# Cross-attention masking moved from an additive score bias on the tensor engine to a multiply of the exponentials on the Vector and Pool engines

A Trainium2 kernel in raw Bass, reviewed for correctness before it was run.

## The reference

~~~python
import numpy as np
import jax
import jax.numpy as jnp
def _softmax(x, axis=-1):
    return jax.nn.softmax(x, axis=axis)
def _gelu(x):
    return jax.nn.gelu(x, approximate=True)
def _silu(x):
    return jax.nn.silu(x)
def _sigmoid(x):
    return jax.nn.sigmoid(x)
def _layernorm(x, axis=-1, eps=1e-05):
    m = jnp.mean(x, axis=axis, keepdims=True)
    v = jnp.var(x, axis=axis, keepdims=True)
    return (x - m) / jnp.sqrt(v + eps)
def _scatter_add(tgt, idx, src, axis=0):
    return tgt.at[idx].add(src)
def _segment_sum(src, seg, n):
    return jax.ops.segment_sum(src, seg, n)
kernel_name = 'mk_decoder_postln_d1_seqx_r4_8301c0'
def setup_inputs(seed: int=0):
    np.random.seed(seed)
    _w = jnp.asarray
    def _rec_inputs():
        import jax
        import jax.numpy as jnp
        _rk = jax.random.key(seed)
        x = -0.0002928 + 1 * jax.random.normal(jax.random.fold_in(_rk, 1), (2, 1024, 256), jnp.float32)
        _lenS = 1024 - jax.random.randint(jax.random.fold_in(_rk, 7), (2,), 0, max(1, 1024 // 4) + 1, jnp.int32)
        _lenS2 = 77 - jax.random.randint(jax.random.fold_in(_rk, 8), (2,), 0, max(1, 77 // 4) + 1, jnp.int32)
        _ctx_1024P = jax.random.normal(jax.random.fold_in(_rk, 11), (2, 16, 256), jnp.float32)
        _ctx_1024c = jax.random.dirichlet(jax.random.fold_in(_rk, 511), 0.3 * jnp.ones((16,), jnp.float32), (2, 77))
        _ctx_1024t = jnp.einsum('bsk,bkd->bsd', _ctx_1024c, _ctx_1024P)
        _ctx_1024t = _ctx_1024t * jax.lax.rsqrt(jnp.mean(jnp.square(_ctx_1024t)) + 1e-12) * 0.953939
        ctx_1024 = -1.39393e-06 + 0.999914 * (_ctx_1024t + 0.3 * jax.random.normal(jax.random.fold_in(_rk, 611), (2, 77, 256), jnp.float32))
        _validS = jnp.arange(1024)[None, :] < _lenS[:, None]
        _validS2 = jnp.arange(77)[None, :] < _lenS2[:, None]
        _causal = jnp.tril(jnp.ones((1024, 1024), dtype=bool))
        mask_SxS2_bf1 = jnp.ones((1024, 77), dtype=bool)
        return (x, ctx_1024, mask_SxS2_bf1)
    x, ctx_1024, mask_SxS2_bf1 = _rec_inputs()
    def _L0_attn_setup():
        import jax, jax.numpy as jnp
        import numpy as np
        N_HEAD = 16
        ROPE_BASE = 10000.0
        def _rotate_half(t):
            d = t.shape[-1] // 2
            return jnp.concatenate([-t[..., d:], t[..., :d]], axis=-1)
        def _rope_cos_sin(T, D, dtype):
            half = D // 2
            theta = 1.0 / ROPE_BASE ** (jnp.arange(half, dtype=dtype) / half)
            pos = jnp.arange(T, dtype=dtype)
            freqs = pos[:, None] * theta[None, :]
            cos = jnp.repeat(jnp.cos(freqs), 2, axis=-1)
            sin = jnp.repeat(jnp.sin(freqs), 2, axis=-1)
            return (cos, sin)
        key = jax.random.key(seed)
        k1, k2, k3 = jax.random.split(key, 3)
        B, T, C = (2, 512, 256)
        x = jax.random.normal(k1, (B, T, C), dtype=jnp.float32)
        w_qkv = jax.random.normal(k2, (C, 3 * C), dtype=jnp.float32) * C ** (-0.5)
        w_proj = jax.random.normal(k3, (C, C), dtype=jnp.float32) * C ** (-0.5)
        return {'x': x, 'w_qkv': w_qkv, 'w_proj': w_proj}
    _L0_attn_all = _L0_attn_setup()
    _L0_attn_in = {k: v for k, v in _L0_attn_all.items() if k in ('w_qkv', 'w_proj')}
    del _L0_attn_all
    def _L0_xattn_setup():
        import jax, jax.numpy as jnp
        import numpy as np
        D_MODEL = 256
        NUM_HEADS = 16
        HEAD_DIM = D_MODEL // NUM_HEADS
        BATCH = 2
        SEQ = 512
        key = jax.random.key(seed)
        ks = jax.random.split(key, 12)
        s = 1.0 / np.sqrt(D_MODEL)
        inp = {'pre_query': jax.random.normal(ks[0], (BATCH, SEQ, D_MODEL), jnp.float32), 'pre_key': jax.random.normal(ks[1], (BATCH, SEQ, D_MODEL), jnp.float32), 'pre_value': jax.random.normal(ks[2], (BATCH, SEQ, D_MODEL), jnp.float32), 'mask': jnp.ones((SEQ, SEQ), dtype=bool), 'Wq': jax.random.normal(ks[3], (D_MODEL, D_MODEL), jnp.float32) * s, 'bq': jax.random.normal(ks[4], (D_MODEL,), jnp.float32) * s, 'Wk': jax.random.normal(ks[5], (D_MODEL, D_MODEL), jnp.float32) * s, 'bk': jax.random.normal(ks[6], (D_MODEL,), jnp.float32) * s, 'Wv': jax.random.normal(ks[7], (D_MODEL, D_MODEL), jnp.float32) * s, 'bv': jax.random.normal(ks[8], (D_MODEL,), jnp.float32) * s, 'Wo': jax.random.normal(ks[9], (D_MODEL, D_MODEL), jnp.float32) * s, 'bo': jax.random.normal(ks[10], (D_MODEL,), jnp.float32) * s}
        return inp
    _L0_xattn_all = _L0_xattn_setup()
    _L0_xattn_in = {k: v for k, v in _L0_xattn_all.items() if k in ('Wq', 'bq', 'Wk', 'bk', 'Wv', 'bv', 'Wo', 'bo')}
    del _L0_xattn_all
    def _L0_ffn_setup():
        import jax, jax.numpy as jnp
        import numpy as np
        D_IN, D_HID = (256, 1024)
        def _ternary(key, shape):
            return jax.random.randint(key, shape, -1, 2).astype(jnp.float32)
        def _tlin(x, w, s):
            return jnp.einsum('bsi,oi->bso', x, w) * s
        key = jax.random.key(seed)
        ks = jax.random.split(key, 12)
        inv = lambda fan: 1.0 / np.sqrt(fan).astype(np.float32)
        return {'x': jax.random.normal(ks[0], (4, 512, D_IN), dtype=jnp.float32), 'w1_w': _ternary(ks[1], (D_HID, D_IN)), 'w1_s': jax.random.uniform(ks[2], (D_HID,), dtype=jnp.float32) * inv(D_IN), 'w2_w': _ternary(ks[3], (D_HID, D_IN)), 'w2_s': jax.random.uniform(ks[4], (D_HID,), dtype=jnp.float32) * inv(D_IN), 'h1_w': _ternary(ks[5], (D_HID, D_HID)), 'h1_s': jax.random.uniform(ks[6], (D_HID,), dtype=jnp.float32) * inv(D_HID), 'h2_w': _ternary(ks[7], (D_HID, D_HID)), 'h2_s': jax.random.uniform(ks[8], (D_HID,), dtype=jnp.float32) * inv(D_HID), 'w3_w': _ternary(ks[9], (D_IN, D_HID)), 'w3_s': jax.random.uniform(ks[10], (D_IN,), dtype=jnp.float32) * inv(D_HID)}
    _L0_ffn_all = _L0_ffn_setup()
    _L0_ffn_in = {k: v for k, v in _L0_ffn_all.items() if k in ('w1_w', 'w1_s', 'w2_w', 'w2_s', 'h1_w', 'h1_s', 'h2_w', 'h2_s', 'w3_w', 'w3_s')}
    del _L0_ffn_all
    return {'x': x, 'ctx_1024': ctx_1024, 'mask_SxS2_bf1': mask_SxS2_bf1, 'L0_attn_w_qkv': _L0_attn_in['w_qkv'], 'L0_attn_w_proj': _L0_attn_in['w_proj'], 'L0_xattn_Wq': _L0_xattn_in['Wq'], 'L0_xattn_bq': _L0_xattn_in['bq'], 'L0_xattn_Wk': _L0_xattn_in['Wk'], 'L0_xattn_bk': _L0_xattn_in['bk'], 'L0_xattn_Wv': _L0_xattn_in['Wv'], 'L0_xattn_bv': _L0_xattn_in['bv'], 'L0_xattn_Wo': _L0_xattn_in['Wo'], 'L0_xattn_bo': _L0_xattn_in['bo'], 'L0_ffn_w1_w': _L0_ffn_in['w1_w'], 'L0_ffn_w1_s': _L0_ffn_in['w1_s'], 'L0_ffn_w2_w': _L0_ffn_in['w2_w'], 'L0_ffn_w2_s': _L0_ffn_in['w2_s'], 'L0_ffn_h1_w': _L0_ffn_in['h1_w'], 'L0_ffn_h1_s': _L0_ffn_in['h1_s'], 'L0_ffn_h2_w': _L0_ffn_in['h2_w'], 'L0_ffn_h2_s': _L0_ffn_in['h2_s'], 'L0_ffn_w3_w': _L0_ffn_in['w3_w'], 'L0_ffn_w3_s': _L0_ffn_in['w3_s']}
def reference(x, ctx_1024, mask_SxS2_bf1, L0_attn_w_qkv, L0_attn_w_proj, L0_xattn_Wq, L0_xattn_bq, L0_xattn_Wk, L0_xattn_bk, L0_xattn_Wv, L0_xattn_bv, L0_xattn_Wo, L0_xattn_bo, L0_ffn_w1_w, L0_ffn_w1_s, L0_ffn_w2_w, L0_ffn_w2_s, L0_ffn_h1_w, L0_ffn_h1_s, L0_ffn_h2_w, L0_ffn_h2_s, L0_ffn_w3_w, L0_ffn_w3_s):
    import jax
    import jax.numpy as jnp
    def _L0_attn_ref(x, w_qkv, w_proj):
        import jax, jax.numpy as jnp
        import numpy as np
        N_HEAD = 16
        ROPE_BASE = 10000.0
        def _rotate_half(t):
            d = t.shape[-1] // 2
            return jnp.concatenate([-t[..., d:], t[..., :d]], axis=-1)
        def _rope_cos_sin(T, D, dtype):
            half = D // 2
            theta = 1.0 / ROPE_BASE ** (jnp.arange(half, dtype=dtype) / half)
            pos = jnp.arange(T, dtype=dtype)
            freqs = pos[:, None] * theta[None, :]
            cos = jnp.repeat(jnp.cos(freqs), 2, axis=-1)
            sin = jnp.repeat(jnp.sin(freqs), 2, axis=-1)
            return (cos, sin)
        B, T, C = x.shape
        H = N_HEAD
        D = C // H
        scale = D ** (-0.5)
        qkv = x @ w_qkv
        q, k, v = jnp.split(qkv, 3, axis=-1)
        to_heads = lambda t: t.reshape(B, T, H, D).transpose(0, 2, 1, 3)
        q, k, v = (to_heads(q), to_heads(k), to_heads(v))
        cos, sin = _rope_cos_sin(T, D, x.dtype)
        q = q * cos + _rotate_half(q) * sin
        k = k * cos + _rotate_half(k) * sin
        att = jnp.einsum('bhtd,bhsd->bhts', q, k) * scale
        causal = jnp.tril(jnp.ones((T, T), dtype=bool))
        att = jnp.where(causal, att, jnp.finfo(att.dtype).min)
        att = jax.nn.softmax(att, axis=-1)
        y = jnp.einsum('bhts,bhsd->bhtd', att, v)
        y = y.transpose(0, 2, 1, 3).reshape(B, T, C)
        return y @ w_proj
    def _L0_xattn_ref(pre_query, pre_key, pre_value, mask, Wq, bq, Wk, bk, Wv, bv, Wo, bo):
        import jax, jax.numpy as jnp
        import numpy as np
        D_MODEL = 256
        NUM_HEADS = 16
        HEAD_DIM = D_MODEL // NUM_HEADS
        BATCH = 2
        SEQ = 512
        b = pre_query.shape[0]
        q = (pre_query @ Wq.T + bq).reshape(b, -1, NUM_HEADS, HEAD_DIM)
        k = (pre_key @ Wk.T + bk).reshape(b, -1, NUM_HEADS, HEAD_DIM)
        v = (pre_value @ Wv.T + bv).reshape(b, -1, NUM_HEADS, HEAD_DIM)
        scores = jnp.einsum('blhd,bLhd->bhlL', q, k) / jnp.sqrt(jnp.float32(HEAD_DIM))
        scores = jnp.where(mask, scores, jnp.float32(-jnp.inf))
        attn = jax.nn.softmax(scores, axis=-1)
        out = jnp.einsum('bhlL,bLhd->blhd', attn, v).reshape(b, -1, D_MODEL)
        return out @ Wo.T + bo
    def _L0_ffn_ref(x, w1_w, w1_s, w2_w, w2_s, h1_w, h1_s, h2_w, h2_s, w3_w, w3_s):
        import jax, jax.numpy as jnp
        import numpy as np
        D_IN, D_HID = (256, 1024)
        def _ternary(key, shape):
            return jax.random.randint(key, shape, -1, 2).astype(jnp.float32)
        def _tlin(x, w, s):
            return jnp.einsum('bsi,oi->bso', x, w) * s
        h = jax.nn.silu(_tlin(x, w1_w, w1_s)) * _tlin(x, w2_w, w2_s)
        h = jax.nn.gelu(_tlin(h, h1_w, h1_s), approximate=False)
        h = jax.nn.gelu(_tlin(h, h2_w, h2_s), approximate=False)
        return _tlin(h, w3_w, w3_s)
    x = _layernorm(x + _L0_attn_ref(x, L0_attn_w_qkv, L0_attn_w_proj), axis=-1)
    x = _layernorm(x + _L0_xattn_ref(x, ctx_1024, ctx_1024, mask_SxS2_bf1, L0_xattn_Wq, L0_xattn_bq, L0_xattn_Wk, L0_xattn_bk, L0_xattn_Wv, L0_xattn_bv, L0_xattn_Wo, L0_xattn_bo), axis=-1)
    x = _layernorm(x + _L0_ffn_ref(x, L0_ffn_w1_w, L0_ffn_w1_s, L0_ffn_w2_w, L0_ffn_w2_s, L0_ffn_h1_w, L0_ffn_h1_s, L0_ffn_h2_w, L0_ffn_h2_s, L0_ffn_w3_w, L0_ffn_w3_s), axis=-1)
    return x
_drawn_inputs = setup_inputs
def setup_inputs(seed=0):
    import zlib
    import numpy as np
    out = dict(_drawn_inputs(seed))
    spreads = {}
    factors = {'L0_xattn_bq': 4.145,
     'L0_xattn_bk': 8.0,
     'L0_ffn_w1_w': 8.0,
     'L0_ffn_w1_s': 8.0,
     'L0_ffn_w2_w': 8.0,
     'L0_ffn_w2_s': 8.0,
     'L0_ffn_h1_w': 8.0,
     'L0_ffn_h1_s': 8.0,
     'L0_ffn_h2_w': 8.0,
     'L0_ffn_h2_s': 8.0,
     'L0_ffn_w3_w': 8.0,
     'L0_ffn_w3_s': 8.0}
    for name, (base, spread) in spreads.items():
        noise = np.random.default_rng([zlib.crc32(name.encode()), seed]).standard_normal(out[name].shape)
        drawn = base * np.exp(spread * noise) if base else spread * noise
        out[name] = jnp.asarray(drawn.astype(out[name].dtype))
    for name, factor in factors.items():
        out[name] = (out[name] * factor).astype(out[name].dtype)
    return out
~~~

## The kernel before

This version passed the check below.

Parts that the change does not touch are left out, as marked.

~~~python
from contextlib import ExitStack
import numpy as np
import concourse.bass as bass
from concourse import mybir
F32 = mybir.dt.float32
F32R = mybir.dt.float32r
BF16 = mybir.dt.bfloat16
U8 = mybir.dt.uint8
U32 = mybir.dt.uint32
I32 = mybir.dt.int32
ALU = mybir.AluOpType
ACT = mybir.ActivationFunctionType
AXX = mybir.AxisListType.X
P = 128
BATCH, T, D, H, HID, CTX = 2, 1024, 256, 16, 1024, 77
DH = D // H
NT = T // P
KD = D // P
KH = HID // P
NP = H // 2
NG = H // 4
SLOT = 64
MROW = 3 * DH
VW = DH + 1
VROW = H * VW + 16
CP = CTX + 1
CHUNK = 512
NC = T // CHUNK
SCALE = DH ** -0.5
EPS = 1e-5
NEG = -3.0e38
QKBUF = 5
FW = [KD * HID, KD * HID, KH * HID, KH * HID, KH * D]
FO = [sum(FW[:i]) for i in range(6)]
PIECES = 32
PW = FO[5] // PIECES
LOWBITS = 0xFFF
UNITS = [(hh, qt, half) for qt in range(NT) for half in range(1 + qt // 4) for hh in (1, 0)]
NU = len(UNITS)
STEPS = [(g, c, kb) for g in range(NG) for c in ((1, 0) if g < NG - 1 else (0, 1)) for kb in range(4 * c + 4)]
LAST = len(STEPS)
NS = LAST // NG
CHUNKS = [(g, c) for g, c, kb in STEPS if kb == 0]
CHUNK_END = [1 + max(s for s in range(LAST) if STEPS[s][:2] == gc) for gc in CHUNKS]
# ... lines 45 to 58 left out
FIRST_STEP = stage_step(0)
FINAL_STEP = y_step(2 * NG - 1)
SHARED = 6
# ... lines 62 to 66 left out
ROUNDS = []
for _s in range(FIRST_STEP, FINAL_STEP + 1):
# ... lines 69 to 71 left out
    if _s == 0:
        EARLY = len(ROUNDS)
ROUND_AT = {r: n for n, r in enumerate(ROUNDS)}
XSTAGE, XTURN, XMAX, XROWS = 8, 7, 6, 5
XLAST = NC * NG
XROUNDS = []
for _s in range(-XSTAGE, XLAST + 2):
# ... lines 79 to 81 left out
    if _s == 0:
        XEARLY = len(XROUNDS)
XROUND_AT = {r: n for n, r in enumerate(XROUNDS)}
XUNITS = [(0, 3), (3, 3), (6, 2)]
XSHARED = 3 * XMAX
XNORM = NG + 2
FFN_STEP = XNORM + NT // 2 + 3
FFN_BANKS = 6
# ... lines 90 to 103 left out
def decoder_layer(nc, a):
    with ExitStack() as ctx:
        def sb(name, shape, dt):
            return ctx.enter_context(nc.sbuf_tensor(name, shape, dt))
        ffn_w = sb("ffn_w", [P, FO[5]], F32)
        w_qkv = sb("w_qkv", [P, KD, 3 * D], F32)
        w_proj = sb("w_proj", [P, KD, D], F32)
        w_q = sb("w_q", [P, KD, D], F32)
        w_o = sb("w_o", [P, KD, D], F32)
        bias_q = sb("bias_q", [P, D], F32)
        bias_k = sb("bias_k", [P, D], F32)
        bias_v = sb("bias_v", [P, D], F32)
        bias_o = sb("bias_o", [P, D], F32)
        scale_w3 = sb("scale_w3", [P, D], F32)
        scales = sb("scales", [P, 4, KH], F32)
        cos_t = sb("cos_t", [P, NT, DH], F32)
        sin_t = sb("sin_t", [P, NT, DH], F32)
        ident = sb("ident", [P, P], F32)
        ident_bf = sb("ident_bf", [P, P], BF16)
        causal_bf = sb("causal_bf", [P, P], BF16)
        ones = sb("ones", [P, 1], F32)
        minus_half = sb("minus_half", [P, 1], F32)
        xmask_bias = sb("xmask_bias", [P, NT, CP], BF16)
        xmask_bias_t = sb("xmask_bias_t", [P, T], BF16)
        kx_t = sb("kx_t", [P, NP, 2 * CP], F32R)
        vx = sb("vx", [P, VROW], F32)
        tok = sb("tok", [P, NT, D], F32)
        low_bits = sb("low_bits", [P, PW], U32)
        low_max = sb("low_max", [P, 1], F32)
        low_any = sb("low_any", [1, 1], I32)
        max_raw = sb("max_raw", [P, 2, 2, 2, NT], F32)
        max_split = sb("max_split", [P, 2, 2, 2, NT], F32R)
        max_rows = sb("max_rows", [32, 2, P], F32R)
        recip = sb("recip", [P, 16], F32)
        stats = sb("stats", [P, 2, 6], F32)
        mean_var = sb("mean_var", [P, 2, 2], F32)
        var_eps = sb("var_eps", [P, 2, 1], F32)
        rstd = sb("rstd", [P, 2, 1], F32)
        arena = (nc.sbuf_base + 31) // 32 * 32
        def at(name, shape, dt, offset):
            return nc.alloc_sbuf_tensor_at(name, shape, dt, offset=arena + offset)
        O_V, O_QK, O_STAGE, O_T = 0, 9216, 25600, 33792
        O_P = O_T + QKBUF * 8192
        O_Y = O_P + 16384
# ... lines 148 to 154 left out
        x_t = at("x_t", [P, KD, T], F32, O_T + 8192 * (QKBUF - 1))
        prob = [at(f"prob{i}", [P, CHUNK], F32, O_P + 2048 * i) for i in range(8)]
        y_sb = at("y_sb", [P, CHUNK], F32, O_Y)
        rope_a = [at(f"rope_a{i}", [P, CHUNK], F32, O_P + 2048 * i) for i in range(2)]
        rope_b = [at(f"rope_b{i}", [P, CHUNK], F32, O_P + 4096 + 2048 * i) for i in range(2)]
        w_kv = at("w_kv", [P, 2, KD, D], F32, O_P + 8192)
        ctx_t = at("ctx_t", [P, KD, CTX], F32, O_P + 12288)
        kx_tok = at("kx_tok", [P, NP, 2, DH], F32, O_P + 13312)
        y_t = [at(f"y_t{i}", [P, KD, P], F32, O_T + 4 * 8192 + 1024 * i) for i in range(2)]
        x1_t = [at(f"x1_t{i}", [P, KD, P], F32, O_T + 4 * 8192 + 2048 + 1024 * i) for i in range(2)]
        resid = [at(f"resid{i}", [P, D], F32, O_T + 4 * 8192 + 4096 + 1024 * i) for i in range(2)]
        qx_t = [at(f"qx_t{i}", [P, T], F32R, O_T + 4096 * i if i < 6 else O_QK + 8192 + 4096 * (i - 6)) for i in range(NP)]
        xmask_u8 = at("xmask_u8", [P, NT, CTX], U8, O_T)
        xmask_t_u8 = at("xmask_t_u8", [CTX, T], U8, O_T + 4096)
        x_hl = [at(f"x_{n}", [P, KD, T], F32R, 8192 * i) for i, n in enumerate(("hi", "lo"))]
        hid = [[at(f"hid{b}_{n}", [P, KH, CHUNK], F32R, 25600 + 32768 * b + 16384 * i)
                for i, n in enumerate(("hi", "lo"))] for b in range(2)]
        act_raw = [at(f"act_raw{i}", [P, CHUNK], F32, 16384 + 2048 * i) for i in range(3)]
        silu_sb = at("silu_sb", [P, CHUNK], F32, 22528)
        resid_f = [at(f"resid_f{i}", [P, D], F32, O_Y + 1024 * i) for i in range(2)]
        bank = [ctx.enter_context(nc.psum_tensor(f"bank{i}", [P, CHUNK], F32)) for i in range(8)]
        def sem(name):
            return ctx.enter_context(nc.semaphore(name))
        w_in, mask_in, ffn_scratch_in, ffn_in = sem("w_in"), sem("mask_in"), sem("ffn_scratch_in"), sem("ffn_in")
        qkv_in = sem("qkv_in")
        set_pool, set_dve = sem("set_pool"), sem("set_dve")
        names = """next_in x_in filled qk_mm v_mm rope_mul rope_add v_evac
            ctx_mm ctx_add ctx_stage ctx_lo ctx_turn ctx_evac
            stage_hi stage_lo round_mm turn_evac rows_evac rows_in0 rows_in1 y_norm
            max_mm max_red max_op score_mm exp_done select_done av_done y_evac
            check_op flag_mm flag_set
            yt_mm yt_evac proj_mm ln_add ln_stats ln_aggr ln_eps ln_rstd ln_done xt_mm xt_evac
            q_mm q_add bo_add x_lo
            xstage_hi xstage_lo xround_mm xturn_evac xrows_evac xrows_in0 xrows_in1 xy_norm
            xmax_mm xmax_red xmax_op xscore_mm xexp_done xav_done xy_evac
            ffn_mm ffn_act ffn_gate act_hi act_lo ffn_out out_done""".split()
        S = {n: sem(n) for n in names}
        first, last = S[names[0]].num, S[names[-1]].num
        assert last - first == len(names) - 1
        def load_sequence(sp, b, arrived):
            sp.dma_start(x_t[:], a["x_t"][bass.ds(b, 1)].rearrange("o (k p) t -> p (o k) t", p=P)).then_inc(arrived, 16)
            sp.dma_start(ctx_t[:], a["ctx_t"][bass.ds(b, 1)].rearrange("o (k p) t -> p (o k) t", p=P)).then_inc(arrived, 16)
            for i, n in enumerate(("w_k", "w_v")):
                sp.dma_start(w_kv[:, i], a[n].rearrange("(k p) n -> p k n", p=P)).then_inc(arrived, 16)
        with nc.Block() as block:
            @block.sync
            def _(sp):
                sp.dma_start(xmask_u8[:], a["mask"].rearrange("(t p) k -> p t k", p=P)).then_inc(mask_in, 16)
                sp.dma_start(xmask_t_u8[:], a["mask_t"]).then_inc(mask_in, 16)
                load_sequence(sp, 0, qkv_in)
                sp.dma_start(w_qkv[:], a["w_qkv"].rearrange("(k p) n -> p k n", p=P)).then_inc(qkv_in, 16)
                sp.dma_start(cos_t[:], a["cos"]).then_inc(qkv_in, 16)
                sp.dma_start(sin_t[:], a["sin"]).then_inc(qkv_in, 16)
            @block.gpsimd
            def _(pool):
                pool.memset(ident[:], 0.0).then_inc(set_pool, 1)
                pool.memset(ident_bf[:], 0.0).then_inc(set_pool, 1)
                pool.memset(causal_bf[:], 0.0).then_inc(set_pool, 1)
                pool.memset(ones[:], 1.0).then_inc(set_pool, 1)
                pool.memset(minus_half[:], -0.5).then_inc(set_pool, 1)
                pool.memset(kx_t[:].bitcast(F32), 0.0).then_inc(set_pool, 1)
                pool.memset(vx[:], 1.0).then_inc(set_pool, 1)
                pool.wait_ge(set_pool, 7)
                for m in (ident, ident_bf):
                    pool.affine_select(out=m[:], in_=m[:], compare_op=ALU.not_equal, fill=1.0, base=0,
                                       pattern=[[-1, P]], channel_multiplier=1).then_inc(set_pool, 1)
                pool.affine_select(out=causal_bf[:], in_=causal_bf[:], compare_op=ALU.is_ge, fill=NEG, base=0,
                                   pattern=[[-1, P]], channel_multiplier=1).then_inc(set_pool, 1)
            @block.vector
            def _(dve):
                dve.memset(xmask_bias[:], 0.0).then_inc(set_dve, 1)
                dve.wait_ge(mask_in, 32)
                dve.wait_ge(set_dve, 1)
                dve.tensor_scalar(xmask_bias[:, :, 0:CTX], xmask_u8[:], 1.0, -NEG, ALU.subtract,
                                  ALU.mult).then_inc(set_dve, 1)
                dve.tensor_scalar(xmask_bias_t[0:CTX], xmask_t_u8[:], 1.0, -NEG, ALU.subtract, ALU.mult).then_inc(set_dve, 1)
        with nc.Fori(0, BATCH) as b:
            with nc.Block() as block:
                build_sequence(nc, block, b, dict(locals()), S)
            nc.all_engine_barrier(sems_to_clear=range(first, last + 1))
def build_sequence(nc, block, b, L, S):
    a = L["a"]
    bank, ident, tok, turned, stage, prob = (L[k] for k in ("bank", "ident", "tok", "turned", "stage", "prob"))
    x_t, qk_tok, x_tok, v_sb, y_sb, kx_t, vx = (L[k] for k in ("x_t", "qk_tok", "x_tok", "v_sb", "y_sb", "kx_t", "vx"))
    w_kv, ctx_t, kx_tok = L["w_kv"], L["ctx_t"], L["kx_tok"]
    max_raw, max_split, max_rows, recip = L["max_raw"], L["max_split"], L["max_rows"], L["recip"]
    y_t, x1_t, resid, resid_f, qx_t = L["y_t"], L["x1_t"], L["resid"], L["resid_f"], L["qx_t"]
    x_hl, hid, act_raw, silu_sb, ffn_w, scales = (L[k] for k in ("x_hl", "hid", "act_raw", "silu_sb", "ffn_w", "scales"))
    stats, mean_var, var_eps, rstd = L["stats"], L["mean_var"], L["var_eps"], L["rstd"]
    low_bits, low_max, low_any = L["low_bits"], L["low_max"], L["low_any"]
    qkv_in, w_in, ffn_in, ffn_scratch_in, set_pool, set_dve = (L[k] for k in ("qkv_in", "w_in", "ffn_in", "ffn_scratch_in", "set_pool", "set_dve"))
    A_BANK, S_BANK, Y_BANK, R_BANK = bank[0:2], bank[2:6], bank[6], bank[7]
    def round_bank(n, early):
        return Y_BANK if n < early and n % 2 else R_BANK
# ... lines 249 to 266 left out
    def _(sp):
# ... lines 268 to 290 left out
        for p in range(NP):
            sp.wait_ge(S["xrows_evac"], p + 1)
            sp.wait_ge(S["xturn_evac"], 2 * p + 2)
            sp.wait_ge(S["xmax_mm"], 3 * (p + 1))
            for hh in range(2):
                for r in range(2):
                    q0 = 16 * hh + 8 * r
                    row = SLOT * hh + MROW + r
                    sp.dma_start(qx_t[p][row:row + 1, :].bitcast(F32), max_rows[q0:q0 + 8, p % 2, :].bitcast(F32)).then_inc(S[f"xrows_in{p % 2}"], 16)
        with sp.If(b < BATCH - 1):
            sp.wait_ge(S["ffn_mm"], 36 * NC - 4)
# ... lines 302 to 309 left out
    def _(pe):
# ... lines 311 to 382 left out
        def score(s, j):
# ... lines 384 to 393 left out
            mm(S_BANK[j][:, 0:CHUNK - q0], qkt(p, 1)[r, P * kb:P * (kb + 1)],
               qkt(p, 0)[r, CHUNK * c + q0:CHUNK * (c + 1)], start=True, stop=True).then_inc(S["score_mm"], 1)
        def values(s):
            g, c, kb = STEPS[s]
# ... lines 398 to 419 left out
        def y_to_features(k, t):
            if t == 0:
                pe.wait_ge(S["xy_norm" if k else "y_norm"], 8 if k else 14)
                pe.wait_ge(S["xmax_red" if k else "max_red"], (3 if k else NU) * NP)
            if t == NT // 2:
                pe.wait_ge(S["xy_norm" if k else "y_norm"], 16)
                pe.wait_ge(S["xy_evac" if k else "exp_done"], XLAST if k else 4 * LAST)
            out = norm_out(k, "yt", t)
            for i in range(KD):
# ... lines 429 to 442 left out
        def project_q(t):
            pe.wait_ge(S["xt_evac"], t + 1)
            out = norm_out(0, "q", t)
            if t == NT // 2:
                pe.wait_ge(S["y_evac"], 2 * NG)
            for i in range(KD):
                m = mm(out[:, 0:D], x1_t[t % 2][:, i], L["w_q"][:, i], start=i == 0, stop=i == KD - 1)
# ... lines 450 to 470 left out
        def x_max(p, u):
# ... lines 472 to 475 left out
            if n >= ahead:
                pe.wait_ge(S["xmax_red"], n - ahead + 1)
            t0, nt = XUNITS[u]
            out = x_unit_bank(n)[:, 0:2 * CP * nt]
            mask = L["xmask_bias"][:, t0:t0 + nt].unsqueeze(2).to_broadcast([P, nt, 2, CP])
            mm(out.rearrange("p (t h k) -> p t h k", h=2, k=CP), L["ident_bf"][:], mask, start=True, stop=False)
            for i in range(nt):
                t = t0 + i
                m = mm(out[:, 2 * CP * i:2 * CP * (i + 1)], qx_t[p][:, P * t:P * (t + 1)], kx_t[:, p], start=False, stop=i == nt - 1)
            m.then_inc(S["xmax_mm"], 1)
        def x_rows(p):
            pe.wait_ge(S["xmax_op"], 2 * (p + 1))
            out = use_round(XROUNDS, XROUND_AT, ("rows", p, 0), "x")
            src = max_split[:, p % 2].rearrange("p h r t -> p (h r t)").bitcast(F32)
            pe.transpose(out[0:32, 0:P], src, ident[:]).then_inc(S["xround_mm"], 1)
        def x_scores(s):
            c, g = divmod(s, NG)
            if c == 0:
                pe.wait_ge(S["xrows_in0"], 64 * (g + 1))
                pe.wait_ge(S["xrows_in1"], 64 * (g + 1))
            if s == 0:
                pe.wait_ge(S["xmax_red"], XSHARED)
            for j in range(4):
                if s:
                    pe.wait_ge(S["xexp_done"], 4 * (s - 1) + j + 1)
                p, hh = 2 * g + j // 2, j % 2
                r = slice(SLOT * hh, SLOT * (hh + 1))
                q = slice(CHUNK * c, CHUNK * (c + 1))
                mm(S_BANK[j][0:CTX, :], L["ident_bf"][0:CTX, 0:CTX], L["xmask_bias_t"][0:CTX, q], start=True, stop=False)
                mm(S_BANK[j][0:CTX, :], kx_t[r, p, CP * hh:CP * hh + CTX], qx_t[p][r, q], start=False, stop=True).then_inc(S["xscore_mm"], 1)
        def x_values(s):
            g = s % NG
            if s == 0:
                values_bank_free(XROUNDS, XEARLY, "x")
            pe.wait_ge(S["xexp_done"], 4 * s + 4)
            if s:
                pe.wait_ge(S["xy_evac"], s)
            for j in range(4):
                m = mm(Y_BANK[32 * j:32 * (j + 1), :], v_window(vx[0:CTX], 4 * g + j),
                       prob[4 * (s % 2) + j][0:CTX, :], start=True, stop=True)
            m.then_inc(S["xav_done"], 1)
        def x_y_turn(n):
            pe.wait_ge(S["xy_evac"], n + 1)
            use_round(XROUNDS, XROUND_AT, ("y", n, 0), "x")
            for i in range(4):
                m = pe.transpose(R_BANK[:, P * i:P * (i + 1)], y_sb[:, P * i:P * (i + 1)], ident[:])
            m.then_inc(S["xround_mm"], 1)
        def group_free(c, n):
            q = 36 * c + n - FFN_BANKS
            if q < 0:
                return
            c, n = q // 36, q % 36
            if n < 16 and n % 2 == 0:
# ... lines 529 to 581 left out
        pe.wait_ge(set_pool, 10)
        pe.wait_ge(set_dve, 3)
        pe.wait_ge(qkv_in, 16 * 7)
        for t in range(NT):
# ... lines 586 to 614 left out
        with pe.If(b == 0):
            pe.wait_ge(S["check_op"], PIECES + 3)
            pe.wait_ge(S["q_add"], NT)
            mm(Y_BANK[0:1, 0:1], low_max[:], L["ones"][:], start=True, stop=True).then_inc(S["flag_mm"], 1)
            pe.wait_ge(S["flag_set"], 1)
        pe.wait_ge(S["q_add"], NT)
# ... lines 621 to 645 left out
    def _(act):
        def evac_round(rounds, at, key, prefix, out, name, rows=P, columns=CHUNK):
            act.wait_ge(S[prefix + "round_mm"], at[key] + 1)
            src = round_bank(at[key], XEARLY if prefix else EARLY)[0:rows, 0:columns]
# ... lines 650 to 656 left out
        def ctx_evac(j):
            act.wait_ge(S["ctx_turn"], j + 1)
            for hh in range(2):
                r = slice(SLOT * hh, SLOT * (hh + 1))
                act.activation(kx_t[r, 4 * j:4 * j + 4, CP * hh:CP * hh + CTX],
                               bank[j][r].rearrange("p (q k) -> p q k", k=P)[:, :, 0:CTX], ACT.Copy).then_inc(S["ctx_evac"], 1)
        def turn_evac(p, i):
            if p >= QKBUF:
# ... lines 665 to 671 left out
        def exps(s, heads):
# ... lines 673 to 676 left out
            for j in heads:
                act.wait_ge(S["score_mm"], 4 * s + j + 1)
                act.activation(prob[4 * (s % 2) + j][:, 0:n], S_BANK[j][:, 0:n], ACT.Exp, scale=SCALE).then_inc(S["exp_done"], 1)
        def yt_evac(k, t):
            n = NT * k + t
# ... lines 682 to 684 left out
            else:
                act.wait_ge(S["score_mm"], 4 * NS * (NG - 1))
            act.activation(y_t[t % 2][:], bank[norm_bank(k, "yt", t)][:, 0:D].rearrange("p (k n) -> p k n", k=KD), ACT.Copy).then_inc(S["yt_evac"], 1)
        def xt_evac(k, t):
# ... lines 689 to 699 left out
        def x_exps(s):
            if s >= 2:
                act.wait_ge(S["xav_done"], s - 1)
            for j in range(4):
                act.wait_ge(S["xscore_mm"], 4 * s + j + 1)
                act.activation(prob[4 * (s % 2) + j][0:CTX], S_BANK[j][0:CTX, :], ACT.Exp, scale=SCALE).then_inc(S["xexp_done"], 1)
        act.wait_ge(set_pool, 10)
        for t in range(NT):
# ... lines 708 to 726 left out
        for s in range(-XSTAGE, FFN_STEP):
# ... lines 728 to 733 left out
            if 0 <= s + XROWS < NP:
# ... lines 735 to 737 left out
                else:
                    act.wait_ge(S[f"rows_in{p % 2}"], 64 * NG)
                evac_round(XROUNDS, XROUND_AT, ("rows", p, 0), "x", max_rows[:, p % 2], "rows_evac", 32, P)
            if s == XNORM:
# ... lines 742 to 761 left out
    def _(dve):
        tt = dve.tensor_tensor
        def rope(t):
# ... lines 765 to 770 left out
            h = DH // 2
            tt(ra, x, cos, ALU.mult).then_inc(S["rope_mul"], 1)
            tt(rb[:, :, 0:h], x[:, :, h:DH], sin[:, :, 0:h], ALU.mult).then_inc(S["rope_mul"], 1)
            tt(rb[:, :, h:DH], x[:, :, 0:h], sin[:, :, h:DH], ALU.mult).then_inc(S["rope_mul"], 1)
        def ctx_add():
            dve.wait_ge(S["ctx_mm"], 1)
            tt(kx_tok[0:CTX].rearrange("p a h e -> p (a h e)"), bank[0][0:CTX, 0:D], L["bias_k"][0:CTX], ALU.add).then_inc(S["ctx_add"], 1)
            dve.wait_ge(S["ctx_mm"], 2)
            tt(vx[0:CTX, 0:H * VW].rearrange("p (h w) -> p h w", w=VW)[:, :, 0:DH],
               bank[1][0:CTX, 0:D].rearrange("p (h e) -> p h e", e=DH),
               L["bias_v"][0:CTX].rearrange("p (h e) -> p h e", e=DH), ALU.add).then_inc(S["ctx_add"], 1)
            dve.wait_ge(S["ctx_add"], 1)
            dve.wait_ge(S["filled"], 3)
# ... lines 784 to 787 left out
            dve.wait_ge(S["ctx_stage"], 2)
            tt(st[:, :, 1], k, st[:, :, 0].bitcast(F32), ALU.subtract).then_inc(S["ctx_stage"], 1)
        def stage_hi(p):
            if p == 0:
# ... lines 792 to 800 left out
            for i in range(2) if p == 0 else ():
                dve.wait_ge(S["stage_hi"], i + 1)
                src = qk_tok[:, i, p].rearrange("p t (h e) -> p (t h) e", h=2)
                tt(stage[i][:, :, 1 if i else 2], src, stage[i][:, :, 0].bitcast(F32), ALU.subtract).then_inc(S["stage_lo"], 1)
        def reduce_unit(p, u):
            n = NU * p + u
# ... lines 807 to 810 left out
            k = min(CHUNK, P * (qt + 1) - CHUNK * half)
            dve.tensor_reduce(max_raw[:, p % 2, hh, half, qt:qt + 1], unit_bank(n)[:, 0:k], AXX, ALU.max).then_inc(S["max_red"], 1)
        def split_max(p):
            raw, sp = max_raw[:, p % 2], max_split[:, p % 2]
            dve.wait_ge(S["max_red"], NU * (p + 1))
            tt(raw[:, :, 0, 4:NT], raw[:, :, 0, 4:NT], raw[:, :, 1, 4:NT], ALU.max).then_inc(S["max_op"], 1)
            dve.wait_ge(S["max_op"], 3 * p + 1)
            if p >= 2:
                dve.wait_ge(S["round_mm"], ROUND_AT[("rows", p - 2, 0)] + 1)
            dve.tensor_scalar(sp[:, :, 0], raw[:, :, 0], -1.0, None, ALU.mult).then_inc(S["max_op"], 1)
            dve.wait_ge(S["max_op"], 3 * p + 2)
            dve.scalar_tensor_tensor(out=sp[:, :, 1], in0=raw[:, :, 0], scalar=-1.0, in1=sp[:, :, 0].bitcast(F32),
                                     op0=ALU.mult, op1=ALU.subtract).then_inc(S["max_op"], 1)
        def y_evac(n, x=""):
            if n:
# ... lines 826 to 829 left out
        def y_norm(n, x=""):
# ... lines 831 to 839 left out
            out = tok[:, 4 * c:4 * c + 4, 4 * DH * g:4 * DH * (g + 1)].rearrange("p i (j e) -> p i j e", e=DH)
            tt(out, y[:, :, :, 0:DH], rc.to_broadcast([P, 4, 4, DH]), ALU.mult).then_inc(S[x + "y_norm"], 1)
        def check_piece(n):
            with dve.If(b == 0):
              if n == 0:
                dve.wait_ge(ffn_in, 16 * 5)
              dve.wait_ge(S["check_op"], n + 1)
              tt(low_bits[:], low_bits[:], ffn_w[:, PW * n:PW * (n + 1)].bitcast(U32), ALU.bitwise_or).then_inc(S["check_op"], 1)
        def ln_stats(n, xr):
            dve.wait_ge(S["ln_add"], n + 1)
# ... lines 850 to 852 left out
        def ln_finish(n, xr):
            dve.wait_ge(S["ln_rstd"], n + 1)
            dve.wait_ge(S["ln_aggr"], n + 1)
            dve.tensor_scalar(tok[:, n % NT], xr, mean_var[:, n % 2, 0:1], rstd[:, n % 2], ALU.subtract, ALU.mult).then_inc(S["ln_done"], 1)
        def residual(k, t):
            n = NT * k + t
# ... lines 859 to 861 left out
            dve.wait_ge(S["bo_add"] if k else S["x_in"], t + 1 if k else 16)
            tt(resid[t % 2][:], bank[norm_bank(k, "proj", t)][:, 0:D], x_tok[:, t], ALU.add).then_inc(S["ln_add"], 1)
            ln_stats(n, resid[t % 2][:])
        def q_add(t):
            dve.wait_ge(S["q_mm"], t + 1)
            tt(qk_tok[:, 0, :, t], bank[norm_bank(0, "q", t)][:, 0:D].rearrange("p (a e) -> p a e", a=NP),
               L["bias_q"][:].rearrange("p (a e) -> p a e", a=NP), ALU.add).then_inc(S["q_add"], 1)
        def x_stage_hi(p):
# ... lines 870 to 875 left out
        def x_reduce(p, u):
            n = 3 * p + u
            if u == 0:
                if p >= 2:
                    dve.wait_ge(S["xmax_op"], 2 * (p - 1))
            dve.wait_ge(S["xmax_mm"], n + 1)
            t0, nt = XUNITS[u]
            src = x_unit_bank(n)[:, 0:2 * CP * nt].rearrange("p (t h k) -> p t h k", h=2, k=CP)[:, :, :, 0:CTX]
            dst = max_raw[:, p % 2, :, 0, t0:t0 + nt].rearrange("p h t -> p t h")
            dve.tensor_reduce(dst, src, AXX, ALU.max).then_inc(S["xmax_red"], 1)
        def x_split_max(p):
            raw, sp = max_raw[:, p % 2], max_split[:, p % 2]
            dve.wait_ge(S["xmax_red"], 3 * (p + 1))
            if p >= 2:
                dve.wait_ge(S["xround_mm"], XROUND_AT[("rows", p - 2, 0)] + 1)
            dve.tensor_scalar(sp[:, :, 0], raw[:, :, 0], -1.0, None, ALU.mult).then_inc(S["xmax_op"], 1)
            dve.wait_ge(S["xmax_op"], 2 * p + 1)
            dve.scalar_tensor_tensor(out=sp[:, :, 1], in0=raw[:, :, 0], scalar=-1.0, in1=sp[:, :, 0].bitcast(F32),
                                     op0=ALU.mult, op1=ALU.subtract).then_inc(S["xmax_op"], 1)
        def input_lo(t):
            dve.wait_ge(S["xt_evac"], NT + t + 1)
            sl = slice(P * t, P * (t + 1))
            tt(x_hl[1][:, :, sl], bank[norm_bank(1, "xt", t)][:, 0:D].rearrange("p (k n) -> p k n", k=KD),
               x_hl[0][:, :, sl].bitcast(F32), ALU.subtract).then_inc(S["x_lo"], 1)
        def norm_work(k, s):
            for what, t in norm_stages(k, s):
                if what == "proj":
                    residual(k, t)
            for what, t in norm_stages(k, s - 1):
                if what == "proj":
                    ln_finish(NT * k + t, resid[t % 2][:])
            for what, t in norm_stages(k, s):
                if what == "q":
                    q_add(t)
                if what == "xt" and k:
                    input_lo(t)
        def hi_part(r, dst):
            dve.tensor_copy(dst, act_raw[r % 3][:]).then_inc(S["act_hi"], 1)
# ... lines 914 to 920 left out
        for s in range(FIRST_STEP, norm_step(NT - 1) + 5):
# ... lines 922 to 930 left out
            for n in range(PIECES):
                if check_steps(n) == s:
                    check_piece(n)
            for n in range(2 * NG):
                if y_step(n) == s:
                    y_norm(n)
                if CHUNK_END[n] == s:
                    y_evac(n)
            norm_work(0, s)
        with dve.If(b == 0):
            dve.wait_ge(S["check_op"], PIECES + 1)
            dve.tensor_scalar(low_bits[:], low_bits[:], LOWBITS, None, ALU.bitwise_and).then_inc(S["check_op"], 1)
            dve.wait_ge(S["check_op"], PIECES + 2)
            dve.tensor_reduce(low_max[:], low_bits[:], AXX, ALU.max).then_inc(S["check_op"], 1)
            dve.wait_ge(S["flag_mm"], 1)
            dve.tensor_copy(low_any[:], Y_BANK[0:1, 0:1]).then_inc(S["flag_set"], 1)
        for s in range(-XSTAGE, FFN_STEP):
            if 0 <= s + XSTAGE < NP:
                x_stage_hi(s + XSTAGE)
            if 0 <= s + XMAX < NP:
                for u in range(3):
                    x_reduce(s + XMAX, u)
                x_split_max(s + XMAX)
            if 0 <= s - 1 < XLAST:
                y_evac(s - 1, "x")
            if 0 <= s - 2 < XLAST:
                y_norm(s - 2, "x")
            norm_work(1, s)
        for c in range(NC):
            for m in range(KH):
                r, n = 24 * c + m, 36 * c + 2 * m + 1
                dve.wait_ge(S["ffn_mm"], n + 1)
                dve.wait_ge(S["ffn_act"], 24 * c + m + 1)
                if r >= 3:
                    dve.wait_ge(S["act_hi"], r - 2)
                    dve.wait_ge(S["act_lo"], r - 2)
                dve.scalar_tensor_tensor(out=act_raw[r % 3][:], in0=bank[n % FFN_BANKS][:], scalar=scales[:, 1, m:m + 1],
                                         in1=silu_sb[:], op0=ALU.mult, op1=ALU.mult).then_inc(S["ffn_gate"], 1)
                dve.wait_ge(S["ffn_gate"], 8 * c + m + 1)
                hi_part(r, hid[0][0][:, m])
                if c == 0:
                    norm_work(1, FFN_STEP + m)
# ... lines 973 to 977 left out
            for i in range(5):
                if i < 4:
# ... lines 980 to 983 left out
                    if t >= 2:
                        dve.wait_ge(S["ln_done"], n - 1)
                    tt(xr[:], bank[(36 * c + 32 + i) % FFN_BANKS][:, 0:D], L["scale_w3"][:], ALU.mult).then_inc(S["ffn_out"], 1)
                    dve.wait_ge(S["ffn_out"], t + 1)
                    tt(xr[:], xr[:], tok[:, t], ALU.add).then_inc(S["ln_add"], 1)
                    ln_stats(n, xr[:])
                if i >= 1:
# ... lines 991 to 993 left out
    def _(pool):
        pt = pool.tensor_tensor
        pool.memset(v_sb[:], 1.0).then_inc(S["filled"], 1)
        pool.memset(stage[0][:, :, 3].bitcast(F32), 0.0).then_inc(S["filled"], 1)
        pool.memset(stage[1][:, :, 3].bitcast(F32), 1.0).then_inc(S["filled"], 1)
        pool.memset(low_bits[:], 0).then_inc(S["check_op"], 1)
        def rope_add(t):
            pool.wait_ge(S["rope_mul"], 3 * (t + 1))
            out = qk_tok[:, :, :, t].rearrange("p a b e -> p (a b) e")
            ra, rb = (r[t % 2][:].rearrange("p (a e) -> p a e", a=2 * NP) for r in (L["rope_a"], L["rope_b"]))
            pt(out, ra, rb, ALU.add).then_inc(S["rope_add"], 1)
        def stage_lo(p):
            for i in range(2):
                pool.wait_ge(S["stage_hi"], 2 * p + i + 1)
                src = qk_tok[:, i, p].rearrange("p t (h e) -> p (t h) e", h=2)
                pt(stage[i][:, :, 1 if i else 2], src, stage[i][:, :, 0].bitcast(F32), ALU.subtract).then_inc(S["stage_lo"], 1)
        def select(s):
            if not on_diagonal(s):
                return
            for j in range(4):
                pool.wait_ge(S["exp_done"], 4 * s + j + 1)
                pr = prob[4 * (s % 2) + j][:, 0:P]
                pool.affine_select(out=pr, in_=pr, compare_op=ALU.is_ge, fill=0.0, base=0,
                                   pattern=[[1, P]], channel_multiplier=-1).then_inc(S["select_done"], 1)
        def ln_rstd(n):
            pool.wait_ge(S["ln_aggr"], n + 1)
            if n >= 2:
                pool.wait_ge(S["ln_done"], n - 1)
            pool.tensor_scalar(var_eps[:, n % 2], mean_var[:, n % 2, 1:2], EPS, None, ALU.add).then_inc(S["ln_eps"], 1)
            pool.wait_ge(S["ln_eps"], n + 1)
            pt(rstd[:, n % 2], var_eps[:, n % 2], L["minus_half"][:], ALU.pow).then_inc(S["ln_rstd"], 1)
        for t in range(NT):
            rope_add(t)
        pool.wait_ge(w_in, 16 * 9)
        for s in range(FIRST_STEP, norm_step(NT - 1) + 5):
            for p in range(1, NP):
                if stage_step(p) == s:
                    stage_lo(p)
            if 0 <= s < LAST:
                select(s)
            for t in range(NT):
                if norm_step(t) + 1 == s:
                    ln_rstd(t)
            for t in range(NT):
                if norm_step(t) + 2 == s:
                    pool.wait_ge(S["ln_done"], t + 1)
                    pt(x_tok[:, t], tok[:, t], L["bias_o"][:], ALU.add).then_inc(S["bo_add"], 1)
        for s in range(-XSTAGE, FFN_STEP):
            if 0 <= s + XSTAGE < NP:
                p = s + XSTAGE
                pool.wait_ge(S["xstage_hi"], p + 1)
                src = qk_tok[:, 0, p].rearrange("p t (h e) -> p (t h) e", h=2)
                pt(stage[0][:, :, 2], src, stage[0][:, :, 0].bitcast(F32), ALU.subtract).then_inc(S["xstage_lo"], 1)
            if 0 <= s - XNORM - 1 < NT:
                ln_rstd(NT + s - XNORM - 1)
        for c in range(NC):
            for r in range(24):
                n = 24 * c + r
                dst = hid[0 if r < 8 or r >= 16 else 1]
                pool.wait_ge(S["act_hi"], n + 1)
                pt(dst[1][:, r % 8], act_raw[n % 3][:], dst[0][:, r % 8].bitcast(F32), ALU.subtract).then_inc(S["act_lo"], 1)
                if c == 0 and FFN_STEP + r - XNORM - 1 < NT:
                    ln_rstd(NT + FFN_STEP + r - XNORM - 1)
            for i in range(4):
                ln_rstd(2 * NT + 4 * c + i)
def rope_tables():
    half = DH // 2
    theta = (np.float32(1.0) / np.float32(10000.0) ** (np.arange(half, dtype=np.float32) / np.float32(half))).astype(np.float32)
    freqs = (np.arange(T, dtype=np.float32)[:, None] * theta[None, :]).astype(np.float32)
    cos = np.repeat(np.cos(freqs), 2, axis=-1).astype(np.float32)
    sin = np.repeat(np.sin(freqs), 2, axis=-1).astype(np.float32)
    sin[:, :half] *= -1
    return [np.ascontiguousarray(t.reshape(NT, P, DH).transpose(1, 0, 2)) for t in (cos, sin)]
def kernel(**inputs):
# ... lines 1068 to 1085 left out
    for name, arr in arrays.items():
        arr = np.ascontiguousarray(arr)
        feeds["in_" + name] = arr
        aps[name] = nc.dram_tensor("in_" + name, arr.shape, mybir.dt.from_np(arr.dtype), kind="ExternalInput").ap()
    for name in ("w1", "w2", "h1", "h2", "w3"):
        aps["scratch_" + name] = nc.dram_tensor("scratch_" + name, arrays[name].shape, F32).ap()
    aps["out"] = nc.dram_tensor("out_0", (BATCH, T, D), F32, kind="ExternalOutput").ap()
# ... lines 1093 to 1096 left out
~~~

## The change

The cross-attention score step previously issued two matmuls per head: an identity matmul that put a bf16 mask bias into PSUM, then the key-query product. The new version keeps only the product, and multiplies the exponentials by a 0/1 mask `xmask_t` before the value matmul. Heads 0 and 1 of each group are masked on the Vector engine and heads 2 and 3 on Pool. Two new semaphores, `xmask_dve` and `xmask_pool`, tell the tensor engine when the probabilities are ready.

~~~diff
--- before.py
+++ after.py
@@ -123,9 +123,9 @@
         causal_bf = sb("causal_bf", [P, P], BF16)
         ones = sb("ones", [P, 1], F32)
         minus_half = sb("minus_half", [P, 1], F32)
         xmask_bias = sb("xmask_bias", [P, NT, CP], BF16)
-        xmask_bias_t = sb("xmask_bias_t", [P, T], BF16)
+        xmask_t = sb("xmask_t", [P, T], BF16)
         kx_t = sb("kx_t", [P, NP, 2 * CP], F32R)
         vx = sb("vx", [P, VROW], F32)
         tok = sb("tok", [P, NT, D], F32)
         low_bits = sb("low_bits", [P, PW], U32)
@@ -185,9 +185,9 @@
             check_op flag_mm flag_set
             yt_mm yt_evac proj_mm ln_add ln_stats ln_aggr ln_eps ln_rstd ln_done xt_mm xt_evac
             q_mm q_add bo_add x_lo
             xstage_hi xstage_lo xround_mm xturn_evac xrows_evac xrows_in0 xrows_in1 xy_norm
-            xmax_mm xmax_red xmax_op xscore_mm xexp_done xav_done xy_evac
+            xmax_mm xmax_red xmax_op xscore_mm xexp_done xmask_dve xmask_pool xav_done xy_evac
             ffn_mm ffn_act ffn_gate act_hi act_lo ffn_out out_done""".split()
         S = {n: sem(n) for n in names}
         first, last = S[names[0]].num, S[names[-1]].num
         assert last - first == len(names) - 1
@@ -226,9 +226,9 @@
                 dve.wait_ge(mask_in, 32)
                 dve.wait_ge(set_dve, 1)
                 dve.tensor_scalar(xmask_bias[:, :, 0:CTX], xmask_u8[:], 1.0, -NEG, ALU.subtract,
                                   ALU.mult).then_inc(set_dve, 1)
-                dve.tensor_scalar(xmask_bias_t[0:CTX], xmask_t_u8[:], 1.0, -NEG, ALU.subtract, ALU.mult).then_inc(set_dve, 1)
+                dve.tensor_copy(xmask_t[0:CTX], xmask_t_u8[:]).then_inc(set_dve, 1)
         with nc.Fori(0, BATCH) as b:
             with nc.Block() as block:
                 build_sequence(nc, block, b, dict(locals()), S)
             nc.all_engine_barrier(sems_to_clear=range(first, last + 1))
@@ -499,16 +499,16 @@
                 if s:
                     pe.wait_ge(S["xexp_done"], 4 * (s - 1) + j + 1)
                 p, hh = 2 * g + j // 2, j % 2
                 r = slice(SLOT * hh, SLOT * (hh + 1))
-                q = slice(CHUNK * c, CHUNK * (c + 1))
-                mm(S_BANK[j][0:CTX, :], L["ident_bf"][0:CTX, 0:CTX], L["xmask_bias_t"][0:CTX, q], start=True, stop=False)
-                mm(S_BANK[j][0:CTX, :], kx_t[r, p, CP * hh:CP * hh + CTX], qx_t[p][r, q], start=False, stop=True).then_inc(S["xscore_mm"], 1)
+                mm(S_BANK[j][0:CTX, :], kx_t[r, p, CP * hh:CP * hh + CTX],
+                   qx_t[p][r, CHUNK * c:CHUNK * (c + 1)], start=True, stop=True).then_inc(S["xscore_mm"], 1)
         def x_values(s):
             g = s % NG
             if s == 0:
                 values_bank_free(XROUNDS, XEARLY, "x")
-            pe.wait_ge(S["xexp_done"], 4 * s + 4)
+            pe.wait_ge(S["xmask_dve"], 2 * s + 2)
+            pe.wait_ge(S["xmask_pool"], 2 * s + 2)
             if s:
                 pe.wait_ge(S["xy_evac"], s)
             for j in range(4):
                 m = mm(Y_BANK[32 * j:32 * (j + 1), :], v_window(vx[0:CTX], 4 * g + j),
@@ -891,8 +891,13 @@
             dve.tensor_scalar(sp[:, :, 0], raw[:, :, 0], -1.0, None, ALU.mult).then_inc(S["xmax_op"], 1)
             dve.wait_ge(S["xmax_op"], 2 * p + 1)
             dve.scalar_tensor_tensor(out=sp[:, :, 1], in0=raw[:, :, 0], scalar=-1.0, in1=sp[:, :, 0].bitcast(F32),
                                      op0=ALU.mult, op1=ALU.subtract).then_inc(S["xmax_op"], 1)
+        def x_mask(s):
+            for j in range(2):
+                dve.wait_ge(S["xexp_done"], 4 * s + j + 1)
+                pr = prob[4 * (s % 2) + j][0:CTX]
+                tt(pr, pr, L["xmask_t"][0:CTX, CHUNK * (s // NG):CHUNK * (s // NG + 1)], ALU.mult).then_inc(S["xmask_dve"], 1)
         def input_lo(t):
             dve.wait_ge(S["xt_evac"], NT + t + 1)
             sl = slice(P * t, P * (t + 1))
             tt(x_hl[1][:, :, sl], bank[norm_bank(1, "xt", t)][:, 0:D].rearrange("p (k n) -> p k n", k=KD),
@@ -950,8 +955,10 @@
             if 0 <= s + XMAX < NP:
                 for u in range(3):
                     x_reduce(s + XMAX, u)
                 x_split_max(s + XMAX)
+            if 0 <= s < XLAST:
+                x_mask(s)
             if 0 <= s - 1 < XLAST:
                 y_evac(s - 1, "x")
             if 0 <= s - 2 < XLAST:
                 y_norm(s - 2, "x")
@@ -1043,8 +1050,13 @@
                 p = s + XSTAGE
                 pool.wait_ge(S["xstage_hi"], p + 1)
                 src = qk_tok[:, 0, p].rearrange("p t (h e) -> p (t h) e", h=2)
                 pt(stage[0][:, :, 2], src, stage[0][:, :, 0].bitcast(F32), ALU.subtract).then_inc(S["xstage_lo"], 1)
+            if 0 <= s < XLAST:
+                for j in range(2, 4):
+                    pool.wait_ge(S["xexp_done"], 4 * s + j + 1)
+                    pr = prob[4 * (s % 2) + j][0:CTX]
+                    pt(pr, pr, L["xmask_t"][0:CTX, CHUNK * (s // NG):CHUNK * (s // NG + 1)], ALU.mult).then_inc(S["xmask_pool"], 1)
             if 0 <= s - XNORM - 1 < NT:
                 ln_rstd(NT + s - XNORM - 1)
         for c in range(NC):
             for r in range(24):
~~~

## The check

The check is the build for the chip, then a run in the instruction-level simulator with its race detector on. The run must end, and the outputs must be finite and agree with the reference within bounds. The ways it can end:

A. it passes
B. a data race: two accesses to the same memory (SBUF, PSUM or DRAM) that nothing orders, a PSUM bank conflict among them
C. a semaphore race: a wait that different increments can meet, or an increment or clear that is not ordered with a wait and can change what the wait sees
D. deadlock or hang: instructions wait on each other for ever, whether the build finds the cycle, the simulator stops, or the run times out
E. NaN or inf turns up in an output or on the way
F. wrong values: finite, but they differ from the reference by more than the check allows
G. a read of memory that was never written or still holds another tile's data, or an access out of bounds
H. the build refuses the kernel: no space, an operand or instruction that the hardware rules do not allow, or a check of the builder such as low-precision accumulation
I. the chip stops the program with an error

## The review, before the run

**Probability buffers.** ACT writes `prob[4 * (s % 2) + j]` and increments `xexp_done`. DVE waits for `4 * s + j + 1` with j = 0, 1; Pool waits for the same expression with j = 2, 3. Each then multiplies in place.

PE reads all four buffers after `pe.wait_ge(S["xmask_dve"], 2 * s + 2)` and the matching Pool wait. Each engine increments twice per s, over s = 0..7, so the totals are 16 and 16 and the last waits ask for 16. The dropped `xexp_done` wait of `4 * s + 4` is implied, because Pool's second mask waited for exactly that.

**Buffer reuse.** `x_exps(s)` rewrites the set of s-2 after `xav_done >= s - 1`. `x_values(s - 2)` makes that increment and itself waited for both masks. ACT is therefore ordered behind the DVE and Pool writes through PE. Later overlays of the area (`hid[1]` low part, the next `w_kv` and `ctx_t`) follow FFN matmuls that PE issues after `x_values`.

**Mask table.** DVE writes `xmask_t[0:CTX]` as the third `set_dve` increment. Pool has no direct wait on `set_dve`. PE waits for `set_dve` 3 before anything else, so the chain PE, `xscore_mm`, ACT, `xexp_done` orders both readers. Rows 77 and above are unwritten, and every read uses `[0:CTX]`.

**Deadlock, the place that deserves least trust.** DVE now blocks at step s on the exponentials of s, ahead of `y_evac(s - 1)`, `y_norm(s - 2)` and `norm_work(1, s)`. This closes a cycle only if PE or ACT needs one of those before issuing scores or exps of s.
- `x_scores(s)` needs `xexp_done` of s-1, and `x_exps(s)` needs `x_values(s - 2)`. That in turn needs masks s-2 and `xy_evac >= s - 2`, from DVE step s-2.
- `x_reduce` and `x_split_max` stay ahead of the mask. The last pair, p = 7, is reduced at step 1, and its `x_rows` at step 2 needs only DVE step 1.
- `x_y_turn(s - 2)` needs `xy_evac >= s - 1`, from DVE step s-1.
- The output norm starts at XNORM = 6. Its first `xy_norm` wait of 8 is met by `y_norm(3)` at DVE step 5, and the wait of 16 by `y_norm(7)` at step 9, after all masks.
- Pool's `ln_rstd(8)` at step 7 follows mask 7. It feeds `ln_finish` on DVE, which no score of step 7 should need.

The exact PE and ACT loop order is not shown, including the `if s == XNORM` branch, so some risk remains there.

**PSUM.** The single F32R matmul now has `start=True, stop=True`, as in the self-attention `score`, so no stale `has_written` bits matter. Reuse of `S_BANK[j]` still waits for `xexp_done` of the previous step. Operand shapes and start partitions of this matmul are unchanged.

**Semaphores.** Both new names lie inside the contiguous list that the barrier clears. Each is incremented by one engine only, and PE waits for the final count before the barrier. The total stays far below 256.

**Operands.** Float32 times bf16 into float32, all SBUF, all starting at partition 0; neither instruction touches PSUM, which Pool could not. `xmask_t` takes the space of the old tile of the same shape and dtype.

**Numerics.** The mask input is all ones, so the multiply is by exactly 1.0, and the former bias was 0. A masked key scoring far above the masked maximum could give inf times 0, but these inputs contain none. The row maximum still comes from the biased `x_max` path.

Chances: A 90%, B 2%, C 1%, D 3%, E 1%, F 1%, G 0.5%, H 1%, I 0.5%.

Forecast: A

## The result

The version passed the check.

## Which parts matter

Each of these was run through the same check:

- the change without its part at lines 510 to 510 (from `pe.wait_ge(S["xexp_done"], 4 * s + 4)`) of the kernel before: failed with a data race ("RaceCondition: Single-core race (core 0) / READ(prob2_67) without proper synchronization with prior op WRITE(prob2_67) which is Pool instruction #203, but this READ is only synchronized with Pool instructions through #202. / Prior Instruction I-7189 :  PL TensorTensor wait:S[xexp_done]>=3 out=[dt.float32@prob2_67_set:[[512, 77], [1, 512]]] in=[dt.float32@prob2_67_set:[[512, 77], [1, 512]], dt.bfloat16@xmask_t_set:[[1024, 77], [1, 512]]] op=AluOpType.mult  update:S[xmask_pool]++1")

## Why

The kernel holds because the consumer's wait moved together with the new last writer of the probabilities.

**The PE read of `prob`.** ACT writes `prob[4 * (s % 2) + j]`. DVE then multiplies j = 0 and 1 in place, and Pool multiplies j = 2 and 3. PE reads all four buffers behind `pe.wait_ge(S["xmask_dve"], 2 * s + 2)` and `pe.wait_ge(S["xmask_pool"], 2 * s + 2)`. Each engine increments its own semaphore twice per s, so s = 7 waits for 16 and 16 increments exist.

The run with the old wait `pe.wait_ge(S["xexp_done"], 4 * s + 4)` decides this point for Pool's half. It failed with "this READ is only synchronized with Pool instructions through #202". The prior writer carries "wait:S[xexp_done]>=3". With `4 * s + j + 1` equal to 3 and j limited to 2 or 3, that is s = 0, j = 2, which is `prob[2]`, matching "prob2_67". The exponential was finished, but Pool's multiply of it was not ordered before the read.

**The ACT overwrite two steps later.** `x_exps(s)` waits for `xav_done` at `s - 1`. That count is reached after `x_values(s - 2)`, which itself waited for both masks of s-2. The mask writes are therefore ordered before the overwrite through PE. A PE wait of `2 * s + 1` on `xmask_pool` would have left Pool's second buffer loose (not run).

**The mask table.** Pool never waits on `set_dve`. PE does, with `pe.wait_ge(set_dve, 3)`, before it issues any score. The chain from PE to `xscore_mm`, ACT, `xexp_done` and Pool carries that order. The count stayed 3 because `tensor_copy` replaced one increment with one.

**PSUM.** The remaining score matmul has `start=True, stop=True`. If it had kept its old `start=False`, then by the Trainium skill's "PSUM — Partial Sum Buffer" it would have added to old contents wherever the written bit was set (not run).

**The second trip of `b`.** Both new names sit in the list that `sems_to_clear=range(first, last + 1)` covers. Left uncleared at 16, they would have satisfied every wait of the second trip at once (not run).

**Progress.** On DVE, step s runs the reductions, then `x_mask(s)`, then `y_evac(s - 1, "x")`. Masking s-1 therefore comes before evacuating the value product that needs it. On Pool, the staging work ends at s = -1, before the first mask at s = 0. PE's step order is left out above; the pass shows that it fits.

**Not settled.** The failing run restored the old wait in place of both new ones and names only the Pool write, so the DVE wait was not tested alone. The mask is all ones, so the product is exact whatever column is read. The pass therefore does not test `CHUNK * (s // NG)`, nor a masked key whose exponential overflows and is then multiplied by 0.

## On a chip

The pass says nothing about time. By the Trainium skill's "SBUF — State Buffer", a Vector instruction with two SBUF inputs and a GpSimd instruction that reads SBUF exclude each other on the shared port, so the two halves of the masking may run one after the other on a chip. Both operands of each multiply start at partition 0 in the code, so none of these multiplies can be the first instruction of the Vector-engine page's hang pair, which needs inputs in different quadrants.

## The review in hindsight

The forecast was right. The deciding step was the first one: it named the writers of each `prob` buffer, counted 16 increments on each new semaphore against a last wait of 16, and showed that dropping `xexp_done` loses nothing because Pool's second mask already waited for `4 * s + 4`. The run with the old wait restored confirms that the old wait leaves Pool's write unordered; the wait on DVE was not tested alone.

The review put the least trust in the absence of a deadlock around DVE's step order. Its walk through the dependencies was sound on the visible lines, and it said openly that the PE and ACT loop order was not shown.

One real gap is in the numerics. It noted that the mask is all ones and concluded that the values are unchanged. It did not add that this also hides any error in the mask's column slice. That slice is right by reading, since `c, g = divmod(s, NG)` makes `s // NG` equal to c, but the review never checked it.

## What to carry to other kernels

When a new in-place step is put between a producer and a consumer, make the consumer wait for the new last writer, and before dropping its old wait check that the new writer's own waits cover it. A wait on the old producer still completes, but leaves the new write unordered, as the run with the old wait showed. If the step is split over two engines, count each engine's increments against the consumer's wait on its own semaphore, and follow the buffer's next overwrite back through that consumer.
